# A change to a kernel

A Trainium2 kernel in raw Bass. Each change is traced through the code before it is run; then its result is given, and at the end why.

## The inputs

From the reference program:

~~~python
kernel_name = 'mk_conv_preact_d1_conv_nchw768_r2_e411df'
_drawn_inputs = setup_inputs
def setup_inputs(seed: int=0):
    np.random.seed(seed)
    _w = jnp.asarray
    def _rec_inputs():
        import jax
        import jax.numpy as jnp
        _gk = jax.random.key(seed)
        x = -0.0002221 + 1 * jax.random.normal(jax.random.fold_in(_gk, 1), (32, 384, 32, 32), jnp.float32)
        return x
    x = _rec_inputs()
    def _L0_conv_setup():
        import jax, jax.numpy as jnp
        import numpy as np
        DIM = 384
        HEADS = 12
        B, C, H, W = (32, DIM, 32, 32)
        key = jax.random.key(seed)
        k1, k2, k3, k4 = jax.random.split(key, 4)
        x = jax.random.normal(k1, (B, C, H, W), dtype=jnp.float32)
        scale = 1.0 / np.sqrt(DIM)
        qkv_w = jax.random.normal(k2, (DIM, DIM), dtype=jnp.float32) * scale
        temp = jnp.ones((HEADS, 1), dtype=jnp.float32)
        out_w = jax.random.normal(k3, (DIM, DIM), dtype=jnp.float32) * scale
        out_b = jax.random.normal(k4, (DIM,), dtype=jnp.float32) * 0.01
        return {'x': x, 'qkv_w': qkv_w, 'temp': temp, 'out_w': out_w, 'out_b': out_b}
    _L0_conv_all = _L0_conv_setup()
    _L0_conv_in = {k: v for k, v in _L0_conv_all.items() if k in ('qkv_w', 'temp', 'out_w', 'out_b')}
    del _L0_conv_all
    return {'x': x, 'L0_conv_qkv_w': _L0_conv_in['qkv_w'], 'L0_conv_temp': _L0_conv_in['temp'], 'L0_conv_out_w': _L0_conv_in['out_w'], 'L0_conv_out_b': _L0_conv_in['out_b']}
def setup_inputs(seed=0):
    import zlib
    import numpy as np
    out = dict(_drawn_inputs(seed))
    spreads = {'L0_conv_temp': (1.0, 0.6)}
    factors = {'L0_conv_out_b': 6.263}
    for name, (base, spread) in spreads.items():
        noise = np.random.default_rng([zlib.crc32(name.encode()), seed]).standard_normal(out[name].shape)
        drawn = base * np.exp(spread * noise) if base else spread * noise
        out[name] = jnp.asarray(drawn.astype(out[name].dtype))
    for name, factor in factors.items():
        out[name] = (out[name] * factor).astype(out[name].dtype)
    return out
~~~

## The kernel

This version passes the check below.

~~~python
from contextlib import ExitStack
import concourse.bass as bass
from concourse import mybir
ALU = mybir.AluOpType
ACT = mybir.ActivationFunctionType
F32 = mybir.dt.float32
F32R = mybir.dt.float32r
I32 = mybir.dt.int32
AX_X = mybir.AxisListType.X
P = 128
GROUPS = 32
GN_EPS = 1e-5
NORM_FLOOR = 1e-12
SUM_FLOOR = 1e-8
SLOTS = 4
BANK = 512
QUAD = 32
RSQRT_SEED = 0x5F3759DF
NEWTON = 3
GN_MEASURED, GN_AGGREGATED, GN_SPREAD, GN_STEPS = 1, 2, 5, 9 + 3 * NEWTON
HEADSUM_STEPS = 4
SM_SHIFTED, SM_PI, SM_PI_SUM, SM_STEPS = 3, 6, 7, 11
U_STEPS = 4
class Image:
    def __init__(self, number, slot):
        self.number, self.slot = number, slot % SLOTS
    def __add__(self, n):
        return Image(self.number + n, self.slot + n)
    def __sub__(self, n):
        return self + -n
    def follows(self, n):
        return not isinstance(self.number, int) or self.number >= n
    def counts(self, each, more=0):
        return self.number * each + more
    def of(self, dram):
        known = isinstance(self.number, int)
        return dram[self.number] if known else dram[bass.ds(self.number, 1)].squeeze(0)
FIRST = Image(0, 0)
def conv_attention(nc, x, qkv_w, temp, out_w, out_b, y):
    B, C, H, W = x.shape
    N = H * W
    HEADS = temp.shape[0]
    D = C // HEADS
    T = C // P
    HPT = P // D
    HALVES = N // BANK
    BLOCKS = N // P
    QUADS = P // QUAD
    PER_GROUP = C // GROUPS // T
    assert D == QUAD and T * P == C and HALVES * BANK == N and PER_GROUP * GROUPS == P
    x_img = x.rearrange("b (p t) h w -> b p (t h w)", t=T)
    y_img = y.rearrange("b (p t) h w -> b p (t h w)", t=T)
    with ExitStack() as ctx:
        def sb(name, shape, dt=F32):
            return ctx.enter_context(nc.sbuf_tensor(name, shape, dt))
        def pb(name, shape):
            return ctx.enter_context(nc.psum_tensor(name, shape, F32))
        def sem(name):
            return ctx.enter_context(nc.semaphore(name))
        X = sb("X", [P, SLOTS, T * N])
        XN = sb("XN", [P, T, N])
        XH = sb("XH", [P, T, N], F32R)
        XL = sb("XL", [P, T, N], F32R)
        WV = sb("WV", [P, 2, T, N])
        WS = sb("WS", [P, 2, T, N])
        UH = sb("UH", [P, T, N], F32R)
        UL = sb("UL", [P, T, N], F32R)
        W1H = sb("W1H", [P, T, C], F32R)
        W1L = sb("W1L", [P, T, C], F32R)
        W2H = sb("W2H", [P, T, C], F32R)
        W2L = sb("W2L", [P, T, C], F32R)
        identity = sb("identity", [P, P])
        group_mean = sb("group_mean", [P, P])
        head_mask = sb("head_mask", [P, T, QUAD])
        ones = sb("ones", [P, P])
        temp_row = sb("temp_row", [1, HEADS])
        temp_o = sb("temp_o", [P, T])
        bias = sb("bias", [P, T])
        stats = sb("stats", [P, T * HALVES, 6])
        part_mv = sb("part_mv", [P, 2])
        wait_cell = sb("wait_cell", [P, 1])
        gmean = sb("gmean", [P, 1])
        dmean = sb("dmean", [P, 1])
        spread = sb("spread", [P, 1])
        gvar = sb("gvar", [P, 1])
        seed = sb("seed", [P, 1])
        root = sb("root", [P, 1])
        root_t = sb("root_t", [P, 2])
        rstd = sb("rstd", [P, 2])
        shift = sb("shift", [P, 2])
        sumsq = sb("sumsq", [P, T])
        inv = sb("inv", [P, 3, T])
        headsum = sb("headsum", [P, T, QUAD])
        ST = sb("ST", [P, BLOCKS, QUAD])
        smax = sb("smax", [P, BLOCKS])
        SE = sb("SE", [P, BLOCKS, HEADS])
        EX = sb("EX", [P, BLOCKS, HEADS])
        ssum = sb("ssum", [P, BLOCKS])
        srec = sb("srec", [P, BLOCKS])
        PI = sb("PI", [P, HEADS, BLOCKS])
        pi_sum = sb("pi_sum", [P, HEADS])
        PIT = sb("PIT", [HEADS * BLOCKS, P])
        PIB = sb("PIB", [P, T, N])
        pick = sb("pick", [P, T, HEADS])
        pi_tot = sb("pi_tot", [P, 3, T])
        dots = sb("dots", [P, 3, T])
        pi_dram = nc.dram_tensor("pi", [HEADS, N], F32).ap()
        acc = pb("acc", [P, T, N])
        scores = pb("scores", [P, BANK])
        turned_pi = scores[0:HEADS * BLOCKS, N // QUADS:N // QUADS + P]
        small = pb("small", [P, BANK])
        gn_ps = small[:, 0:2]
        tot_ps = small[:, 16:16 + HEADS]
        temp_ps = scores[:, 0:HEADS]
        first_loaded = [sem(f"first_loaded_{t}") for t in range(T)]
        x_loaded = sem("x_loaded")
        y_stored = sem("y_stored")
        w1_loaded = sem("w1_loaded")
        w2_loaded = sem("w2_loaded")
        consts_loaded = sem("consts_loaded")
        masks_step = sem("masks_step")
        ones_set = sem("ones_set")
        temp_spread = sem("temp_spread")
        temp_kept = sem("temp_kept")
        weights_turned = sem("weights_turned")
        weights_hi = sem("weights_hi")
        weights_lo = sem("weights_lo")
        gn_step = sem("gn_step")
        gmean_done = sem("gmean_done")
        gvar_done = sem("gvar_done")
        xn_done = sem("xn_done")
        xh_done = sem("xh_done")
        xl_done = sem("xl_done")
        m1_done = sem("m1_done")
        squared = sem("squared")
        w_kept = sem("w_kept")
        headsum_step = sem("headsum_step")
        scores_done = sem("scores_done")
        sm_step = sem("sm_step")
        exp_done = sem("exp_done")
        pi_turned = sem("pi_turned")
        pi_kept = sem("pi_kept")
        pi_written = sem("pi_written")
        tot_done = sem("tot_done")
        pi_spread = [sem(f"pi_spread_{t}") for t in range(T)]
        u_step = sem("u_step")
        uh_done = sem("uh_done")
        ul_done = sem("ul_done")
        m2_done = sem("m2_done")
        y_done = sem("y_done")
        def turned(k):
            return acc[:, k // 2, (k % 2) * BANK:(k % 2) * BANK + C]
        raw_w1 = WV[:, 0].rearrange("p t n -> p (t n)")[:, 0:T * C].rearrange("p (t c) -> p t c", t=T)
        raw_w2 = WS[:, 0].rearrange("p t n -> p (t n)")[:, 0:T * C]
        def has(j):
            return not isinstance(j.number, int) or 0 <= j.number < B
        def norm_of(j):
            n = j.slot % 2
            return rstd[:, n:n + 1], shift[:, n:n + 1]
        def w_tile(j, t):
            return WV[:, j.slot % 2, t, :]
        def square_tile(j, t):
            return WS[:, j.slot % 2, t, :]
        def x_tile(j, t):
            return X[:, j.slot, t * N:(t + 1) * N]
        def pipeline(eng, step, first, last):
            loop_first, loop_end = 2, B - 2
            assert (loop_end - loop_first) % SLOTS == 0
            for i in range(first, loop_first):
                step(Image(i, i))
            with eng.Fori(loop_first, loop_end - SLOTS + 1, SLOTS) as i:
                for k in range(SLOTS):
                    step(Image(i + k, loop_first + k))
            for i in range(loop_end, last + 1):
                step(Image(i, i))
        block = ctx.enter_context(nc.Block())
        @block.sync
        def _(sp):
            def load(j):
                if has(j):
                    if j.follows(2):
                        sp.wait_ge(x_loaded, j.counts(16, -16))
                    sp.dma_start(X[:, j.slot, :], j.of(x_img)).then_inc(x_loaded, 16)
            for t in range(T):
                sp.dma_start(x_tile(FIRST, t), FIRST.of(x_img)[:, t * N:(t + 1) * N]).then_inc(first_loaded[t], 16)
            sp.dma_start(raw_w1, qkv_w.rearrange("(t p) c -> p t c", t=T)).then_inc(w1_loaded, 16)
            sp.dma_start(raw_w2, out_w.rearrange("(p t) o -> p (t o)", t=T)).then_inc(w2_loaded, 16)
            for j in range(1, SLOTS):
                load(Image(j, j))
            def store(j, t):
                if has(j):
                    sp.wait_ge(y_done, j.counts(T, t + 1))
                    sp.dma_start(j.of(y_img)[:, t * N:(t + 1) * N], x_tile(j, t)).then_inc(y_stored, 16)
            def spread_pi(j):
                if has(j):
                    sp.wait_ge(pi_kept, j.counts(1, 1))
                    sp.dma_start(pi_dram.rearrange("h (b n) -> (h b) n", n=P), PIT[:]).then_inc(pi_written, 16)
                    sp.wait_ge(pi_written, j.counts(16, 16))
                    for t in range(T):
                        sp.dma_start(PIB[:, t, :], pi_dram[t * HPT:(t + 1) * HPT].unsqueeze(1).to_broadcast([HPT, D, N]))\
                            .then_inc(pi_spread[t], 16)
            def step(i):
                store(i - 2, 2)
                if has(i - 2) and has(i + 2):
                    sp.wait_ge(y_stored, (i - 2).counts(T * 16, T * 16))
                    load(i + 2)
                spread_pi(i)
                store(i - 1, 0)
                store(i - 1, 1)
            pipeline(sp, step, 0, B + 1)
            sp.wait_ge(y_stored, B * T * 16)
        @block.gpsimd
        def _(pool):
            pool.memset(identity[:], 0.0).then_inc(masks_step, 1)
            pool.memset(group_mean[:], 1.0 / PER_GROUP).then_inc(masks_step, 1)
            pool.memset(head_mask[:], 1.0).then_inc(masks_step, 1)
            pool.wait_ge(masks_step, 3)
            groups = group_mean[:].rearrange("p (g k) -> p g k", k=PER_GROUP)
            pool.affine_select(out=identity[:], in_=identity[:], compare_op=ALU.not_equal, fill=1.0, base=0,
                               pattern=[[-1, P]], channel_multiplier=1).then_inc(masks_step, 1)
            pool.affine_select(out=groups, in_=groups, compare_op=ALU.is_ge, fill=0.0, base=0,
                               pattern=[[-PER_GROUP, GROUPS], [0, PER_GROUP]],
                               channel_multiplier=1).then_inc(masks_step, 1)
            pool.affine_select(out=head_mask[:], in_=head_mask[:], compare_op=ALU.is_ge, fill=0.0, base=0,
                               pattern=[[P, T], [-D, QUAD]], channel_multiplier=1).then_inc(masks_step, 1)
            pool.wait_ge(masks_step, 6)
            pool.affine_select(out=groups, in_=groups, compare_op=ALU.is_ge, fill=0.0, base=PER_GROUP - 1,
                               pattern=[[PER_GROUP, GROUPS], [0, PER_GROUP]],
                               channel_multiplier=-1).then_inc(masks_step, 1)
            pool.affine_select(out=head_mask[:], in_=head_mask[:], compare_op=ALU.is_ge, fill=0.0, base=D - 1,
                               pattern=[[-P, T], [D, QUAD]], channel_multiplier=-1).then_inc(masks_step, 1)
            def u_lo(j, t):
                if has(j):
                    pool.wait_ge(uh_done, j.counts(T, t + 1))
                    if j.follows(1):
                        pool.wait_ge(m2_done, j.counts(T))
                    pool.tensor_tensor(UL[:, t, :], w_tile(j, t), UH[:, t, :].bitcast(F32),
                                       ALU.subtract).then_inc(ul_done, 1)
            def x_lo(j, t):
                if has(j) and j.follows(1):
                    pool.wait_ge(xn_done, j.counts(T, t + 1))
                    pool.wait_ge(xh_done, j.counts(T, t + 1))
                    pool.wait_ge(m1_done, j.counts(T))
                    pool.tensor_tensor(XL[:, t, :], XN[:, t, :], XH[:, t, :].bitcast(F32),
                                       ALU.subtract).then_inc(xl_done, 1)
            def step(i):
                for t in range(T):
                    u_lo(i - 1, t)
                for t in range(T):
                    x_lo(i + 1, t)
            pipeline(pool, step, 0, B)
        @block.scalar
        def _(act):
            act.dma_start(temp_row[:], temp.rearrange("h a -> a h")).then_inc(consts_loaded, 16)
            act.dma_start(bias[:], out_b.rearrange("(p t) -> p t", t=T)).then_inc(consts_loaded, 16)
            for k in range(2 * T):
                act.wait_ge(weights_turned, k + 1)
                act.activation(W1H[:, k, :] if k < T else W2H[:, k - T, :], turned(k), ACT.Copy,
                               scale=1.0 if k < T else -1.0).then_inc(weights_hi, 1)
            def step(i):
                def u_hi(t):
                    j = i - 1
                    if has(j):
                        act.wait_ge(u_step, U_STEPS * j.counts(T, t + 1))
                        if j.follows(1):
                            act.wait_ge(m2_done, j.counts(T))
                        if j.follows(1):
                            act.wait_ge(ul_done, j.counts(T, t + 1 - T))
                        act.activation(UH[:, t, :], w_tile(j, t), ACT.Copy).then_inc(uh_done, 1)
                def square_w(t):
                    if has(i):
                        act.wait_ge(m1_done, i.counts(T, t + 1))
                        if i.follows(2):
                            act.wait_ge(u_step, U_STEPS * i.counts(T, t + 1 - 2 * T))
                            act.wait_ge(scores_done, i.counts(1, -1))
                        if i.follows(1):
                            act.wait_ge(headsum_step, i.counts(HEADSUM_STEPS))
                        act.activation(square_tile(i, t), acc[:, t, :], ACT.Square,
                                       accum_out=sumsq[:, t:t + 1]).then_inc(squared, 1)
                def keep_w(t):
                    if has(i):
                        act.wait_ge(m1_done, i.counts(T, t + 1))
                        if i.follows(2):
                            act.wait_ge(uh_done, i.counts(T, t + 1 - 2 * T))
                            act.wait_ge(ul_done, i.counts(T, t + 1 - 2 * T))
                        act.activation(w_tile(i, t), acc[:, t, :], ACT.Copy).then_inc(w_kept, 1)
                def normalise(t):
                    j = i + 1
                    if has(j) and j.follows(1):
                        rstd_j, shift_j = norm_of(j)
                        act.wait_ge(gn_step, j.counts(GN_STEPS, GN_STEPS))
                        act.wait_ge(xl_done, j.counts(T, t + 1 - T))
                        act.activation(XN[:, t, :], x_tile(j, t), ACT.Identity, bias=shift_j,
                                       scale=rstd_j).then_inc(xn_done, 1)
                def x_hi(t):
                    j = i + 1
                    if has(j):
                        rstd_j, shift_j = norm_of(j)
                        act.wait_ge(gn_step, j.counts(GN_STEPS, GN_STEPS))
                        if j.follows(1):
                            act.wait_ge(m1_done, j.counts(T))
                            act.wait_ge(xl_done, j.counts(T, t + 1 - T))
                        act.activation(XH[:, t, :], x_tile(j, t), ACT.Identity, bias=shift_j,
                                       scale=rstd_j).then_inc(xh_done, 1)
                def exponentials():
                    if has(i):
                        act.wait_ge(sm_step, i.counts(SM_STEPS, SM_SHIFTED))
                        act.activation(EX[:], SE[:], ACT.Exp).then_inc(exp_done, 1)
                def keep_pi():
                    if has(i):
                        act.wait_ge(pi_turned, i.counts(1, 1))
                        if i.follows(1):
                            act.wait_ge(pi_written, i.counts(16))
                        act.activation(PIT[:], turned_pi, ACT.Copy).then_inc(pi_kept, 1)
                square_w(0)
                keep_w(0)
                u_hi(0)
                square_w(1)
                u_hi(1)
                keep_w(1)
                u_hi(2)
                square_w(2)
                keep_w(2)
                normalise(0)
                x_hi(0)
                exponentials()
                normalise(1)
                keep_pi()
                x_hi(1)
                normalise(2)
                x_hi(2)
            pipeline(act, step, -1, B)
        @block.tensor
        def _(pe):
            def turn_weights(ks):
                columns1 = raw_w1.rearrange("p o (c k) -> p k o c", k=T)
                columns2 = raw_w2.rearrange("p (m o c) -> p o m c", m=T, o=T)
                for k in ks:
                    for m in range(T):
                        raw = columns1[:, k, m, :] if k < T else columns2[:, k - T, m, :]
                        last = pe.transpose(turned(k)[:, m * P:(m + 1) * P], raw, identity[:])
                    last.then_inc(weights_turned, 1)
            def term(out, m, left, right, n, k):
                w, r = left[n == 1], right[n == 2]
                for h in range(HALVES):
                    last = pe.matmul(out[:, h * BANK:(h + 1) * BANK], w[:, k, m * P:(m + 1) * P],
                                     r[:, k, h * BANK:(h + 1) * BANK], start=(n == 0 and k == 0),
                                     stop=(n == 2 and k == T - 1))
                return last
            def product(out, m, left, right, before, inside):
                order = [(n, k) for k in range(T) for n in (0, 1)] + [(2, k) for k in range(T)]
                for n, k in order:
                    before(n, k)
                    if (n, k) in inside:
                        inside[n, k]()
                    last = term(out, m, left, right, n, k)
                return last
            def first_product(i, t, inside):
                def before(n, k):
                    if t == 0 and n == 0:
                        pe.wait_ge(xh_done, i.counts(T, k + 1))
                    if t == 0 and n == 2:
                        pe.wait_ge(xl_done, i.counts(T, k + 1))
                if has(i):
                    if i.follows(2):
                        pe.wait_ge(y_done, i.counts(T, t + 1 - 2 * T))
                    elif i.follows(1):
                        pe.wait_ge(squared, i.counts(T, t + 1 - T))
                        pe.wait_ge(w_kept, i.counts(T, t + 1 - T))
                    product(acc[:, t, :], t, (W1H, W1L), (XH, XL), before, inside).then_inc(m1_done, 1)
            def second_product(j, t, inside):
                def before(n, k):
                    if t == 0 and n == 0:
                        pe.wait_ge(uh_done, j.counts(T, k + 1))
                    if t == 0 and n == 2:
                        pe.wait_ge(ul_done, j.counts(T, k + 1))
                if not has(j):
                    for other in inside.values():
                        other()
                    return
                pe.wait_ge(squared, (j + 1).counts(T, t + 1))
                pe.wait_ge(w_kept, (j + 1).counts(T, t + 1))
                product(acc[:, t, :], t, (W2H, W2L), (UH, UL), before, inside).then_inc(m2_done, 1)
            def last_product(j):
                for k in range(T):
                    last_k = k == T - 1
                    for n, t in [(n, t) for n in (0, 1) for t in range(T)] + [(2, t) for t in range(T)]:
                        if n == 0 and t == 0:
                            pe.wait_ge(uh_done, j.counts(T, k + 1))
                        if n == 2 and t == 0:
                            pe.wait_ge(ul_done, j.counts(T, k + 1))
                        if n == 0 and k == 0:
                            pe.wait_ge(y_done, j.counts(T, t + 1 - T))
                        last = term(acc[:, t, :], t, (W2H, W2L), (UH, UL), n, k)
                        if n == 2 and last_k:
                            last.then_inc(m2_done, 1)
            def group_means(j):
                if has(j):
                    if has(j - 2):
                        pe.wait_ge(sm_step, (j - 2).counts(SM_STEPS, SM_PI_SUM + 1))
                    pe.wait_ge(gn_step, j.counts(GN_STEPS, GN_AGGREGATED))
                    pe.matmul(gn_ps[:, 0:1], group_mean[:], part_mv[:, 0:1], start=True, stop=True).then_inc(gmean_done, 1)
            def group_variances(j):
                if has(j):
                    pe.wait_ge(gn_step, j.counts(GN_STEPS, GN_SPREAD))
                    pe.matmul(gn_ps[:, 1:2], group_mean[:], spread[:], start=True, stop=True).then_inc(gvar_done, 1)
            def head_sums(i):
                if not has(i):
                    return
                pe.wait_ge(headsum_step, i.counts(HEADSUM_STEPS, HEADSUM_STEPS))
                pe.wait_ge(squared, i.counts(T, T))
                if i.follows(1):
                    pe.wait_ge(sm_step, i.counts(SM_STEPS, 1 - SM_STEPS))
                if i.follows(1):
                    pe.wait_ge(pi_kept, i.counts(1))
                for t in range(T):
                    for q in range(QUADS):
                        block_q = square_tile(i, t).rearrange("p (b q r) -> p q b r", q=QUADS, r=QUAD)[:, q]
                        last = pe.matmul(scores[q * QUAD:(q + 1) * QUAD, 0:N // QUADS], headsum[:, t, :],
                                         block_q, start=(t == 0), stop=(t == T - 1))
                last.then_inc(scores_done, 1)
            def pi_sums(i):
                if has(i):
                    pe.wait_ge(sm_step, i.counts(SM_STEPS, SM_PI_SUM))
                    pe.matmul(tot_ps, ones[:], pi_sum[:], start=True, stop=True).then_inc(tot_done, 1)
            def turn_pi(i):
                if has(i):
                    pe.wait_ge(sm_step, i.counts(SM_STEPS, SM_PI))
                    pe.transpose(turned_pi, PI[:].rearrange("p h b -> p (h b)"), identity[:]).then_inc(pi_turned, 1)
            def step(i):
                if not has(i) and has(i - 1):
                    last_product(i - 1)
                    return
                def means(j):
                    return lambda: group_means(j)
                def variances(j):
                    return lambda: group_variances(j)
                early = {0: ({}, {(0, 0): means(i + 1)}, {(0, 0): variances(i + 1)}),
                         1: ({(2, 0): means(i + 1), (2, 1): variances(i + 1)}, {}, {})}.get(i.number if not i.follows(2) else None, ({}, {}, {}))
                for t in range(T):
                    first_product(i, t, early[t])
                second_product(i - 1, 0, {(2, 0): lambda: head_sums(i)})
                second_product(i - 1, 1, {(1, 1): lambda: turn_pi(i), (2, 0): lambda: pi_sums(i)})
                second_product(i - 1, 2, {(1, 1): means(i + 2), (2, 2): variances(i + 2)} if i.follows(1) else {})
            pe.wait_ge(masks_step, 8)
            group_means(FIRST)
            pe.wait_ge(w1_loaded, 16)
            turn_weights(range(T))
            group_variances(FIRST)
            pe.wait_ge(w2_loaded, 16)
            turn_weights(range(T, 2 * T))
            pe.wait_ge(consts_loaded, 32)
            pe.wait_ge(ones_set, 1)
            pe.matmul(temp_ps, ones[0:1, :], temp_row[0:1, :], start=True, stop=True).then_inc(temp_spread, 1)
            pe.wait_ge(weights_lo, 2 * T)
            pipeline(pe, step, 0, B)
        @block.vector
        def _(dve):
            def at_channels(out, per_head):
                return dve.tensor_tensor(out, head_mask[:, :, 0:HEADS],
                                         per_head.unsqueeze(1).to_broadcast([P, T, HEADS]), ALU.mult)
            dve.memset(ones[:], 1.0).then_inc(ones_set, 1)
            def weights_lower():
                for k in range(2 * T):
                    dve.wait_ge(weights_hi, k + 1)
                    hi, lo = (W1H[:, k, :], W1L[:, k, :]) if k < T else (W2H[:, k - T, :], W2L[:, k - T, :])
                    dve.scalar_tensor_tensor(lo, turned(k), 1.0 if k < T else -1.0, hi.bitcast(F32), ALU.mult,
                                             ALU.subtract).then_inc(weights_lo, 1)
                dve.wait_ge(temp_spread, 1)
                at_channels(pick[:], temp_ps).then_inc(temp_kept, 1)
                dve.wait_ge(temp_kept, 1)
                dve.tensor_reduce(temp_o[:], pick[:], AX_X, ALU.add).then_inc(temp_kept, 1)
            def chain(semaphore, base):
                done = [0]
                def link(instruction, follows=True):
                    done[0] += 1
                    instruction.then_inc(semaphore, 1)
                    if follows:
                        dve.wait_ge(semaphore, base + done[0])
                return link
            def group_stats(j, tiles):
                if not has(j):
                    return
                if j.follows(1):
                    dve.wait_ge(x_loaded, j.counts(16))
                for t in tiles:
                    if not j.follows(1):
                        dve.wait_ge(first_loaded[t], 16)
                    for h in range(HALVES):
                        last = dve.bn_stats(stats[:, t * HALVES + h, :], x_tile(j, t)[:, h * BANK:(h + 1) * BANK])
                    if t == T - 1:
                        last.then_inc(gn_step, 1)
            def group_moments(j):
                if not has(j):
                    return
                dve.wait_ge(gn_step, j.counts(GN_STEPS, GN_MEASURED))
                dve.memset(wait_cell[:], 0.0)
                dve.bn_aggr(part_mv[:], stats[:].rearrange("p k s -> p (k s)")).then_inc(gn_step, 1)
            def group_spread(j):
                if not has(j):
                    return
                link = chain(gn_step, j.counts(GN_STEPS, GN_AGGREGATED))
                dve.wait_ge(gmean_done, j.counts(1, 1))
                link(dve.tensor_copy(gmean[:], gn_ps[:, 0:1]))
                link(dve.tensor_tensor(dmean[:], part_mv[:, 0:1], gmean[:], ALU.subtract))
                link(dve.scalar_tensor_tensor(spread[:], dmean[:], dmean[:, 0:1], part_mv[:, 1:2], ALU.mult, ALU.add),
                     follows=False)
            def group_norm(j):
                if not has(j):
                    return
                link = chain(gn_step, j.counts(GN_STEPS, GN_SPREAD))
                rstd_j, shift_j = norm_of(j)
                dve.wait_ge(gvar_done, j.counts(1, 1))
                link(dve.tensor_scalar(gvar[:], gn_ps[:, 1:2], GN_EPS, None, ALU.add))
                link(dve.tensor_scalar(seed[:].bitcast(I32), gvar[:].bitcast(I32), 1, None, ALU.logical_shift_right))
                link(dve.tensor_scalar(root[:].bitcast(I32), seed[:].bitcast(I32), -1.0, float(RSQRT_SEED),
                                       ALU.mult, ALU.add))
                for n in range(NEWTON):
                    link(dve.scalar_tensor_tensor(root_t[:, 0:1], root[:], root[:, 0:1], gvar[:], ALU.mult, ALU.mult))
                    link(dve.tensor_scalar(root_t[:, 1:2], root_t[:, 0:1], -0.5, 1.5, ALU.mult, ALU.add))
                    if n == NEWTON - 1 and j.follows(2):
                        dve.wait_ge(xn_done, j.counts(T, -T))
                        dve.wait_ge(xh_done, j.counts(T, -T))
                    link(dve.tensor_tensor(rstd_j if n == NEWTON - 1 else root[:], root[:], root_t[:, 1:2], ALU.mult))
                link(dve.scalar_tensor_tensor(shift_j, gmean[:], -1.0, rstd_j, ALU.mult, ALU.mult), follows=False)
            def normalise_first():
                rstd_j, shift_j = norm_of(FIRST)
                dve.wait_ge(gn_step, GN_STEPS)
                for t in range(T):
                    dve.tensor_scalar(XN[:, t, :], x_tile(FIRST, t), rstd_j, shift_j, ALU.mult, ALU.add)\
                        .then_inc(xn_done, 1)
                    dve.wait_ge(xn_done, t + 1)
                    dve.wait_ge(xh_done, t + 1)
                    dve.tensor_tensor(XL[:, t, :], XN[:, t, :], XH[:, t, :].bitcast(F32), ALU.subtract)\
                        .then_inc(xl_done, 1)
            def head_sum_weights(j):
                if not has(j):
                    return
                link = chain(headsum_step, j.counts(HEADSUM_STEPS))
                dve.wait_ge(squared, j.counts(T, T))
                link(dve.tensor_scalar(inv[:, 0, :], sumsq[:], NORM_FLOOR ** 2, None, ALU.max))
                link(dve.reciprocal(inv[:, 1, :], inv[:, 0, :]))
                if not j.follows(1):
                    dve.wait_ge(temp_kept, 2)
                link(dve.tensor_tensor(inv[:, 2, :], inv[:, 1, :], temp_o[:], ALU.mult))
                if j.follows(1):
                    dve.wait_ge(scores_done, j.counts(1))
                link(dve.tensor_tensor(headsum[:], head_mask[:],
                                       inv[:, 2, :].unsqueeze(2).to_broadcast([P, T, QUAD]), ALU.mult), follows=False)
            def softmax_shift(j):
                if not has(j):
                    return
                link = chain(sm_step, j.counts(SM_STEPS))
                dve.wait_ge(scores_done, j.counts(1, 1))
                link(dve.transpose(ST[:].rearrange("p b h -> p (b h)"), scores[:, 0:N // QUADS]))
                link(dve.tensor_reduce(smax[:], ST[:, :, 0:HEADS], AX_X, ALU.max))
                link(dve.tensor_tensor(SE[:], ST[:, :, 0:HEADS],
                                       smax[:].unsqueeze(2).to_broadcast([P, BLOCKS, HEADS]), ALU.subtract),
                     follows=False)
            def softmax_divide(j):
                if not has(j):
                    return
                link = chain(sm_step, j.counts(SM_STEPS, SM_SHIFTED))
                dve.wait_ge(exp_done, j.counts(1, 1))
                link(dve.tensor_reduce(ssum[:], EX[:], AX_X, ALU.add))
                link(dve.reciprocal(srec[:], ssum[:]))
                if j.follows(1):
                    dve.wait_ge(pi_turned, j.counts(1))
                link(dve.tensor_tensor(PI[:].rearrange("p h b -> p b h"), EX[:], srec[:].unsqueeze(2).to_broadcast([P, BLOCKS, HEADS]), ALU.mult))
                if j.follows(1):
                    dve.wait_ge(tot_done, j.counts(1))
                link(dve.tensor_reduce(pi_sum[:], PI[:], AX_X, ALU.add), follows=False)
            def pi_totals(j):
                if not has(j):
                    return
                link = chain(sm_step, j.counts(SM_STEPS, SM_PI_SUM))
                dve.wait_ge(tot_done, j.counts(1, 1))
                link(at_channels(pick[:], tot_ps))
                link(dve.tensor_reduce(pi_tot[:, 0, :], pick[:], AX_X, ALU.add))
                link(dve.tensor_scalar(pi_tot[:, 1, :], pi_tot[:, 0, :], SUM_FLOOR, None, ALU.add))
                link(dve.reciprocal(pi_tot[:, 2, :], pi_tot[:, 1, :]))
            def weigh(j, t):
                if not has(j):
                    return
                link = chain(u_step, U_STEPS * j.counts(T, t))
                dve.wait_ge(pi_spread[t], j.counts(16, 16))
                dve.wait_ge(squared, j.counts(T, t + 1))
                dve.wait_ge(w_kept, j.counts(T, t + 1))
                dve.wait_ge(scores_done, j.counts(1, 1))
                link(dve.tensor_tensor_reduce(square_tile(j, t), PIB[:, t, :], square_tile(j, t), 1.0, 0.0, ALU.mult, ALU.add,
                                              dots[:, 0, t:t + 1]))
                link(dve.tensor_scalar(dots[:, 1, t:t + 1], dots[:, 0, t:t + 1], pi_tot[:, 2, t:t + 1], 1.0,
                                       ALU.mult, ALU.add))
                link(dve.reciprocal(dots[:, 2, t:t + 1], dots[:, 1, t:t + 1]))
                link(dve.scalar_tensor_tensor(w_tile(j, t), w_tile(j, t), dots[:, 2, t:t + 1], PIB[:, t, :], ALU.mult,
                                              ALU.mult), follows=False)
            def finish(j, t):
                if not has(j):
                    return
                dve.wait_ge(m2_done, j.counts(T, t + 1))
                dve.scalar_tensor_tensor(x_tile(j, t), acc[:, t, :], bias[:, t:t + 1], x_tile(j, t),
                                         ALU.add, ALU.add).then_inc(y_done, 1)
            def step(i):
                weigh(i - 1, 0)
                finish(i - 2, 2)
                weigh(i - 1, 1)
                weigh(i - 1, 2)
                if i.follows(0):
                    group_norm(i + 1)
                head_sum_weights(i)
                group_stats(i + 2, [0])
                softmax_shift(i)
                softmax_divide(i)
                group_stats(i + 2, range(1, T))
                group_moments(i + 2)
                finish(i - 1, 0)
                pi_totals(i)
                finish(i - 1, 1)
                group_spread(i + 2)
            group_stats(FIRST, range(T))
            group_moments(FIRST)
            group_spread(FIRST)
            group_norm(FIRST)
            weights_lower()
            normalise_first()
            pipeline(dve, step, -1, B + 1)
_INS = ["x", "L0_conv_qkv_w", "L0_conv_temp", "L0_conv_out_w", "L0_conv_out_b"]
def kernel(**inputs):
    import numpy as _np
    import concourse.bacc as _bacc
    from concourse import mybir as _mybir
    from concourse.bass_utils import run_bass_kernel_spmd as _run
    nc = _bacc.Bacc("TRN2", target_bir_lowering=False, num_devices=1)
    arrays, args = {}, []
    for name in _INS:
        a = _np.ascontiguousarray(inputs[name])
        arrays[f"in_{name}"] = a
        args.append(nc.dram_tensor(f"in_{name}", a.shape, _mybir.dt.from_np(a.dtype), kind="ExternalInput").ap())
    shape = arrays["in_x"].shape
    args.append(nc.dram_tensor("out_y", shape, _mybir.dt.float32, kind="ExternalOutput").ap())
    conv_attention(nc, *args)
    r = _run(nc, [arrays], core_ids=[0])
    return r.results[0]["out_y"]
~~~

## The check

Each version is built for the chip and then run in the instruction-level simulator with its race detector on. The run must end, and the outputs must be finite and agree with the reference within bounds. A version can fail by a data race, a semaphore race, a deadlock, NaN or inf, wrong values, a read of memory that it has not written, or a refusal by the build. The simulator fills memory that was never written with NaN and refuses most reads of bytes that still belong to an earlier tile. The race detector takes semaphore waits and drains, with what follows from them, as order. Queue order serves between TensorE's matmuls and transposes, except in the row-tile case below; on another engine it does not order a compute instruction's write after an earlier compute instruction's read, whatever the distance. It also counts as data races, when nothing orders them, two engines on one PSUM bank and 32-partition quadrant, reads included; two matmuls from different row tiles of one tiling mode into one bank and quadrant; and two Pool instructions in which different Q7 cores both read or both write the same 16 partitions, the cores being counted from each operand's start partition. A wait on an engine's compute instruction covers its earlier compute instructions. Most reads of SBUF or PSUM bytes last written under another tensor's name are refused, padding included.

## Change 1, to the kernel above

~~~diff
--- before.py
+++ after.py
@@ -17,7 +17,7 @@
 QUAD = 32
 RSQRT_SEED = 0x5F3759DF
 NEWTON = 3
-GN_MEASURED, GN_AGGREGATED, GN_SPREAD, GN_STEPS = 1, 2, 5, 9 + 3 * NEWTON
+GN_MEASURED, GN_AGGREGATED, GN_VARIANCES, GN_STEPS = 1, 2, 8, 12 + 3 * NEWTON
 HEADSUM_STEPS = 4
 SM_SHIFTED, SM_PI, SM_PI_SUM, SM_STEPS = 3, 6, 7, 11
 U_STEPS = 4
@@ -70,24 +70,26 @@
         W2H = sb("W2H", [P, T, C], F32R)
         W2L = sb("W2L", [P, T, C], F32R)
         identity = sb("identity", [P, P])
-        group_mean = sb("group_mean", [P, P])
         head_mask = sb("head_mask", [P, T, QUAD])
         ones = sb("ones", [P, P])
         temp_row = sb("temp_row", [1, HEADS])
         temp_o = sb("temp_o", [P, T])
         bias = sb("bias", [P, T])
         stats = sb("stats", [P, T * HALVES, 6])
-        part_mv = sb("part_mv", [P, 2])
         wait_cell = sb("wait_cell", [P, 1])
-        gmean = sb("gmean", [P, 1])
-        dmean = sb("dmean", [P, 1])
-        spread = sb("spread", [P, 1])
-        gvar = sb("gvar", [P, 1])
-        seed = sb("seed", [P, 1])
-        root = sb("root", [P, 1])
-        root_t = sb("root_t", [P, 2])
-        rstd = sb("rstd", [P, 2])
-        shift = sb("shift", [P, 2])
+        part_mv = sb("part_mv", [P, 2, QUAD])
+        turned_mv = sb("turned_mv", [P, 2, QUAD])
+        gsum = sb("gsum", [P, QUAD // PER_GROUP])
+        dmean = sb("dmean", [P, QUAD])
+        dmean2 = sb("dmean2", [P, QUAD])
+        spread = sb("spread", [P, QUAD])
+        gvarsum = sb("gvarsum", [P, QUAD // PER_GROUP])
+        gvar = sb("gvar", [P, QUAD // PER_GROUP])
+        seed = sb("seed", [P, QUAD // PER_GROUP])
+        root = sb("root", [P, QUAD // PER_GROUP])
+        root_t = sb("root_t", [P, 2, QUAD // PER_GROUP])
+        turned_norm = sb("turned_norm", [P, 2, QUAD])
+        norm = sb("norm", [P, 2, 2, QUAD])
         sumsq = sb("sumsq", [P, T])
         inv = sb("inv", [P, 3, T])
         headsum = sb("headsum", [P, T, QUAD])
@@ -109,8 +111,7 @@
         scores = pb("scores", [P, BANK])
         turned_pi = scores[0:HEADS * BLOCKS, N // QUADS:N // QUADS + P]
         small = pb("small", [P, BANK])
-        gn_ps = small[:, 0:2]
-        tot_ps = small[:, 16:16 + HEADS]
+        tot_ps = small[:, 0:HEADS]
         temp_ps = scores[:, 0:HEADS]
         first_loaded = [sem(f"first_loaded_{t}") for t in range(T)]
         x_loaded = sem("x_loaded")
@@ -126,8 +127,6 @@
         weights_hi = sem("weights_hi")
         weights_lo = sem("weights_lo")
         gn_step = sem("gn_step")
-        gmean_done = sem("gmean_done")
-        gvar_done = sem("gvar_done")
         xn_done = sem("xn_done")
         xh_done = sem("xh_done")
         xl_done = sem("xl_done")
@@ -155,8 +154,7 @@
         def has(j):
             return not isinstance(j.number, int) or 0 <= j.number < B
         def norm_of(j):
-            n = j.slot % 2
-            return rstd[:, n:n + 1], shift[:, n:n + 1]
+            return norm[:, j.slot % 2, 0, 0:1], norm[:, j.slot % 2, 1, 0:1]
         def w_tile(j, t):
             return WV[:, j.slot % 2, t, :]
         def square_tile(j, t):
@@ -212,21 +210,13 @@
         @block.gpsimd
         def _(pool):
             pool.memset(identity[:], 0.0).then_inc(masks_step, 1)
-            pool.memset(group_mean[:], 1.0 / PER_GROUP).then_inc(masks_step, 1)
             pool.memset(head_mask[:], 1.0).then_inc(masks_step, 1)
-            pool.wait_ge(masks_step, 3)
-            groups = group_mean[:].rearrange("p (g k) -> p g k", k=PER_GROUP)
+            pool.wait_ge(masks_step, 2)
             pool.affine_select(out=identity[:], in_=identity[:], compare_op=ALU.not_equal, fill=1.0, base=0,
                                pattern=[[-1, P]], channel_multiplier=1).then_inc(masks_step, 1)
-            pool.affine_select(out=groups, in_=groups, compare_op=ALU.is_ge, fill=0.0, base=0,
-                               pattern=[[-PER_GROUP, GROUPS], [0, PER_GROUP]],
-                               channel_multiplier=1).then_inc(masks_step, 1)
             pool.affine_select(out=head_mask[:], in_=head_mask[:], compare_op=ALU.is_ge, fill=0.0, base=0,
                                pattern=[[P, T], [-D, QUAD]], channel_multiplier=1).then_inc(masks_step, 1)
-            pool.wait_ge(masks_step, 6)
-            pool.affine_select(out=groups, in_=groups, compare_op=ALU.is_ge, fill=0.0, base=PER_GROUP - 1,
-                               pattern=[[PER_GROUP, GROUPS], [0, PER_GROUP]],
-                               channel_multiplier=-1).then_inc(masks_step, 1)
+            pool.wait_ge(masks_step, 4)
             pool.affine_select(out=head_mask[:], in_=head_mask[:], compare_op=ALU.is_ge, fill=0.0, base=D - 1,
                                pattern=[[-P, T], [D, QUAD]], channel_multiplier=-1).then_inc(masks_step, 1)
             def u_lo(j, t):
@@ -355,7 +345,7 @@
                         inside[n, k]()
                     last = term(out, m, left, right, n, k)
                 return last
-            def first_product(i, t, inside):
+            def first_product(i, t):
                 def before(n, k):
                     if t == 0 and n == 0:
                         pe.wait_ge(xh_done, i.counts(T, k + 1))
@@ -367,7 +357,7 @@
                     elif i.follows(1):
                         pe.wait_ge(squared, i.counts(T, t + 1 - T))
                         pe.wait_ge(w_kept, i.counts(T, t + 1 - T))
-                    product(acc[:, t, :], t, (W1H, W1L), (XH, XL), before, inside).then_inc(m1_done, 1)
+                    product(acc[:, t, :], t, (W1H, W1L), (XH, XL), before, {}).then_inc(m1_done, 1)
             def second_product(j, t, inside):
                 def before(n, k):
                     if t == 0 and n == 0:
@@ -394,16 +384,6 @@
                         last = term(acc[:, t, :], t, (W2H, W2L), (UH, UL), n, k)
                         if n == 2 and last_k:
                             last.then_inc(m2_done, 1)
-            def group_means(j):
-                if has(j):
-                    if has(j - 2):
-                        pe.wait_ge(sm_step, (j - 2).counts(SM_STEPS, SM_PI_SUM + 1))
-                    pe.wait_ge(gn_step, j.counts(GN_STEPS, GN_AGGREGATED))
-                    pe.matmul(gn_ps[:, 0:1], group_mean[:], part_mv[:, 0:1], start=True, stop=True).then_inc(gmean_done, 1)
-            def group_variances(j):
-                if has(j):
-                    pe.wait_ge(gn_step, j.counts(GN_STEPS, GN_SPREAD))
-                    pe.matmul(gn_ps[:, 1:2], group_mean[:], spread[:], start=True, stop=True).then_inc(gvar_done, 1)
             def head_sums(i):
                 if not has(i):
                     return
@@ -431,22 +411,14 @@
                 if not has(i) and has(i - 1):
                     last_product(i - 1)
                     return
-                def means(j):
-                    return lambda: group_means(j)
-                def variances(j):
-                    return lambda: group_variances(j)
-                early = {0: ({}, {(0, 0): means(i + 1)}, {(0, 0): variances(i + 1)}),
-                         1: ({(2, 0): means(i + 1), (2, 1): variances(i + 1)}, {}, {})}.get(i.number if not i.follows(2) else None, ({}, {}, {}))
                 for t in range(T):
-                    first_product(i, t, early[t])
+                    first_product(i, t)
                 second_product(i - 1, 0, {(2, 0): lambda: head_sums(i)})
                 second_product(i - 1, 1, {(1, 1): lambda: turn_pi(i), (2, 0): lambda: pi_sums(i)})
-                second_product(i - 1, 2, {(1, 1): means(i + 2), (2, 2): variances(i + 2)} if i.follows(1) else {})
-            pe.wait_ge(masks_step, 8)
-            group_means(FIRST)
+                second_product(i - 1, 2, {})
+            pe.wait_ge(masks_step, 5)
             pe.wait_ge(w1_loaded, 16)
             turn_weights(range(T))
-            group_variances(FIRST)
             pe.wait_ge(w2_loaded, 16)
             turn_weights(range(T, 2 * T))
             pe.wait_ge(consts_loaded, 32)
@@ -460,6 +432,7 @@
                 return dve.tensor_tensor(out, head_mask[:, :, 0:HEADS],
                                          per_head.unsqueeze(1).to_broadcast([P, T, HEADS]), ALU.mult)
             dve.memset(ones[:], 1.0).then_inc(ones_set, 1)
+            dve.memset(part_mv[:], 0.0).then_inc(ones_set, 1)
             def weights_lower():
                 for k in range(2 * T):
                     dve.wait_ge(weights_hi, k + 1)
@@ -495,34 +468,46 @@
                     return
                 dve.wait_ge(gn_step, j.counts(GN_STEPS, GN_MEASURED))
                 dve.memset(wait_cell[:], 0.0)
-                dve.bn_aggr(part_mv[:], stats[:].rearrange("p k s -> p (k s)")).then_inc(gn_step, 1)
-            def group_spread(j):
+                dve.bn_aggr(part_mv[:, :, 0], stats[:].rearrange("p k s -> p (k s)")).then_inc(gn_step, 1)
+            def over_groups(row):
+                return row.rearrange("p (g k) -> p g k", k=PER_GROUP)
+            def to_partitions(row):
+                return row.unsqueeze(2).to_broadcast([P, QUAD // PER_GROUP, PER_GROUP])
+            def group_variances(j):
                 if not has(j):
                     return
                 link = chain(gn_step, j.counts(GN_STEPS, GN_AGGREGATED))
-                dve.wait_ge(gmean_done, j.counts(1, 1))
-                link(dve.tensor_copy(gmean[:], gn_ps[:, 0:1]))
-                link(dve.tensor_tensor(dmean[:], part_mv[:, 0:1], gmean[:], ALU.subtract))
-                link(dve.scalar_tensor_tensor(spread[:], dmean[:], dmean[:, 0:1], part_mv[:, 1:2], ALU.mult, ALU.add),
-                     follows=False)
+                dve.wait_ge(gn_step, j.counts(GN_STEPS, GN_AGGREGATED))
+                link(dve.transpose(turned_mv[:].rearrange("p k q -> p (k q)"), part_mv[:].rearrange("p k q -> p (k q)")))
+                link(dve.tensor_reduce(gsum[:], over_groups(turned_mv[:, 0, :]), AX_X, ALU.add))
+                link(dve.scalar_tensor_tensor(over_groups(dmean[:]), to_partitions(gsum[:]), 1.0 / PER_GROUP,
+                                              over_groups(turned_mv[:, 0, :]), ALU.mult, ALU.subtract))
+                link(dve.tensor_tensor(dmean2[:], dmean[:], dmean[:], ALU.mult))
+                link(dve.tensor_tensor(spread[:], dmean2[:], turned_mv[:, 1, :], ALU.add))
+                link(dve.tensor_reduce(gvarsum[:], over_groups(spread[:]), AX_X, ALU.add), follows=False)
             def group_norm(j):
                 if not has(j):
                     return
-                link = chain(gn_step, j.counts(GN_STEPS, GN_SPREAD))
-                rstd_j, shift_j = norm_of(j)
-                dve.wait_ge(gvar_done, j.counts(1, 1))
-                link(dve.tensor_scalar(gvar[:], gn_ps[:, 1:2], GN_EPS, None, ALU.add))
+                link = chain(gn_step, j.counts(GN_STEPS, GN_VARIANCES))
+                dve.wait_ge(gn_step, j.counts(GN_STEPS, GN_VARIANCES))
+                link(dve.tensor_scalar(gvar[:], gvarsum[:], 1.0 / PER_GROUP, GN_EPS, ALU.mult, ALU.add))
                 link(dve.tensor_scalar(seed[:].bitcast(I32), gvar[:].bitcast(I32), 1, None, ALU.logical_shift_right))
                 link(dve.tensor_scalar(root[:].bitcast(I32), seed[:].bitcast(I32), -1.0, float(RSQRT_SEED),
                                        ALU.mult, ALU.add))
                 for n in range(NEWTON):
-                    link(dve.scalar_tensor_tensor(root_t[:, 0:1], root[:], root[:, 0:1], gvar[:], ALU.mult, ALU.mult))
-                    link(dve.tensor_scalar(root_t[:, 1:2], root_t[:, 0:1], -0.5, 1.5, ALU.mult, ALU.add))
-                    if n == NEWTON - 1 and j.follows(2):
-                        dve.wait_ge(xn_done, j.counts(T, -T))
-                        dve.wait_ge(xh_done, j.counts(T, -T))
-                    link(dve.tensor_tensor(rstd_j if n == NEWTON - 1 else root[:], root[:], root_t[:, 1:2], ALU.mult))
-                link(dve.scalar_tensor_tensor(shift_j, gmean[:], -1.0, rstd_j, ALU.mult, ALU.mult), follows=False)
+                    link(dve.scalar_tensor_tensor(root_t[:, 0, :], root[:], -0.5, root[:], ALU.mult, ALU.mult))
+                    link(dve.tensor_tensor(root_t[:, 1, :], root_t[:, 0, :], gvar[:], ALU.mult))
+                    if n < NEWTON - 1:
+                        link(dve.scalar_tensor_tensor(root[:], root_t[:, 1, :], 1.5, root[:], ALU.add, ALU.mult))
+                link(dve.scalar_tensor_tensor(over_groups(turned_norm[:, 0, :]), to_partitions(root_t[:, 1, :]), 1.5,
+                                              to_partitions(root[:]), ALU.add, ALU.mult))
+                link(dve.scalar_tensor_tensor(over_groups(turned_norm[:, 1, :]), to_partitions(gsum[:]),
+                                              -1.0 / PER_GROUP, over_groups(turned_norm[:, 0, :]), ALU.mult, ALU.mult))
+                if j.follows(2):
+                    dve.wait_ge(xn_done, j.counts(T, -T))
+                    dve.wait_ge(xh_done, j.counts(T, -T))
+                link(dve.transpose(norm[:, j.slot % 2].rearrange("p k q -> p (k q)"),
+                                   turned_norm[:].rearrange("p k q -> p (k q)")), follows=False)
             def normalise_first():
                 rstd_j, shift_j = norm_of(FIRST)
                 dve.wait_ge(gn_step, GN_STEPS)
@@ -616,10 +601,11 @@
                 finish(i - 1, 0)
                 pi_totals(i)
                 finish(i - 1, 1)
-                group_spread(i + 2)
+                group_variances(i + 2)
             group_stats(FIRST, range(T))
+            dve.wait_ge(ones_set, 2)
             group_moments(FIRST)
-            group_spread(FIRST)
+            group_variances(FIRST)
             group_norm(FIRST)
             weights_lower()
             normalise_first()
~~~

### Trace

1. The diff, hunk by hunk.
- Constants: `GN_VARIANCES` = 8 replaces `GN_SPREAD` = 5; `GN_STEPS` goes from 9 + 9 = 18 to 12 + 9 = 21.
- SBUF: `group_mean` goes; `part_mv` becomes [128, 2, 32]; `turned_mv`, `gsum`, `dmean2`, `gvarsum`, `turned_norm` and `norm` [128, 2, 2, 32] are new; `rstd` and `shift` go.
- PSUM: `gn_ps` goes; `tot_ps` starts at column 0 of `small`.
- Semaphores `gmean_done` and `gvar_done` go.
- `norm_of` returns column 0 of two `norm` rows.
- Pool: the `group_mean` masks go; thresholds are 2, 4 and 5 on `masks_step`.
- PE: both group matmuls and their `inside` hooks go.
- DVE: a memset of `part_mv` raises `ones_set`; `group_variances` and `group_norm` are rewritten with 32x32 transposes; startup waits `ones_set` >= 2.

2. Pool masks. Two memsets give 2, two selects give 4, the last `head_mask` select gives 5. The PE waits `masks_step` 5. These counts agree.

3. Is `part_mv` fully written before its first transpose? The memset covers all 64 columns, `dve.wait_ge(ones_set, 2)` precedes the first `bn_aggr`, and that writes `part_mv[:, :, 0]`, two elements at stride 32. The rest stays 0.0. The PE's `ones_set` >= 1 needs only the first memset, issued first on the in-order DVE. Closed.

4. Are the layout and arithmetic right? `PER_GROUP` = 384 / 32 / 3 = 4, so a quadrant holds 8 whole groups. The transpose puts partition 32a+q's mean at `turned_mv[32a, 0, q]` and its variance at `turned_mv[32a, 1, q]`. `gsum` is [128, 8]; `dmean` = gsum/4 - mean, whose square matches the old one. `gvar` = gvarsum/4 + 1e-5. Newton: t0 = -0.5 r², t1 = t0·gvar, r = (t1 + 1.5)·r, the usual form. Rows other than 32a hold zeros, so `gvar` = 1e-5 there and all is finite. The last transpose returns rstd and shift to column 0 of each block. The values are right once every write has landed.

5. Operand rules. All new operands are fp32 or the existing int32 bitcasts in SBUF, starting at partition 0. The two transposes are [128, 64], multiples of 32 on both axes. The `to_broadcast` inputs are stepped reads only. Nothing here touches PSUM. Closed.

6. Count `gn_step` for image 0. `bn_stats` last: 1. `bn_aggr`: 2. `group_variances`: transpose 3, reduce 4, `dmean` 5, `dmean2` 6, `spread` 7, `gvarsum` 8. That meets `GN_VARIANCES` = 8.
`group_norm`: `gvar` 9, `seed` 10, `root` 11. Trip n = 0: 12, 13, 14. Trip n = 1: 15, 16, 17. Trip n = 2 skips the root update: 18, 19. `turned_norm[:, 0, :]`: 20. `turned_norm[:, 1, :]`: 21. The transpose into `norm`: 22.
The constant says 21. Recounted as a formula: 8 + 3 + (3·3 - 1) + 3 = 22. The disagreement is real: an image adds 22 and every base assumes 21.

7. Who relies on 21? ACT's first pass, `step(-1)`, reaches `x_hi(0)` with j = 0: `act.wait_ge(gn_step, j.counts(GN_STEPS, GN_STEPS))` is `gn_step` >= 21. The guards under `j.follows(1)` do not apply. It then reads `norm[:, 0, 0, 0:1]` and `norm[:, 0, 1, 0:1]` as scale and bias. Value 21 comes from the `turned_norm[:, 1, :]` instruction; the writer of `norm` is the one after it, which raises 22.

8. Does another chain order ACT's read after that transpose? ACT's earlier waits are `weights_turned` 1 to 6, raised by PE transposes. Those follow `masks_step` 5, the weight DMAs and queue order; none waits on a DVE instruction after the memsets. `weights_lo`, `temp_kept` and `xn_done` are not waited on by ACT before `x_hi(0)`. So a DVE write of `norm` and an ACT read of it have no order between them. Late weights may make the bytes good in time, but between these two instructions the detector counts only waits and drains, with what follows from them, not timing.

9. DVE's own read in `normalise_first` also waits 21. Before it, `weights_lower` ends in a wait on `temp_kept` >= 1, whose instruction follows the transpose on DVE; a wait covers earlier ones. That read is ordered, by luck of position.

10. Image 1. Actual value at start 22. `group_moments(1)` waits `gn_step` >= 21 + 1 = 22, already met by image 0's transpose, while the last `bn_stats` raises 23. `bn_aggr` then reads `stats` with only the `wait_cell` memset between. The check credits only waits and drains here, so this read-after-write on DVE is unordered too. Each chain link of image 1 likewise waits one increment short: `group_variances(1)` bases on 23, while its transpose raises 25 and the following reduce waits for 24. The drift grows by one an image: for image 2 the base is 42 against 44 reached, and for image 31 it is 651 against 682.

11. Could this hang, or be a semaphore race instead? The actual count always exceeds the target, so no wait starves. All increments of `gn_step` come from DVE in one stream, and none clears it. A threshold met by a fixed earlier increment is too weak a wait rather than an ambiguous one.

12. Other removed waits. The `gn_ps` guard on `sm_step` protected only the removed matmuls. `tot_ps` now begins at column 0, still in `small`. Each `pi_sums(i)` waits `sm_step` at `SM_PI_SUM` of image i, past all 11 steps of image i-1, including the read of `tot_ps`. `gsum` is read by `group_norm(i+1)` before `group_variances(i+2)` rewrites it. `turned_norm` rewrites follow later chain waits in issue terms, weakened by the drift.

13. Weighing. The constant 21 against 22 increments is certain. First met is ACT's unordered read of `norm` against DVE's transpose in image 0; the `stats` read of image 1 follows. A read of unwritten `norm` or stale values would need an unlucky schedule, while the missing order stands on every schedule. The forecast is a data race.

Verdict before the run: it fails with a data race (chance of passing: 3 in 100).

### Result

The version failed with a data race.

~~~text
RaceCondition: Single-core race (core 0)
READ(norm) without proper synchronization with prior op WRITE(norm) which is DVE instruction #30, but this READ is only synchronized with DVE instructions through #29.
Prior Instruction I-2648 : DVE StreamTranspose wait:S[gn_step]>=21 out=[dt.float32@norm_set:[[128, 128], [1, 64]]] in=[dt.float32@turned_norm_set:[[64, 128], [1, 64]]]  update:S[gn_step]++1
Current Instruction I-578 : ACT Activation wait:S[gn_step]>=21 out=[dt.float32r@XH_set:[[3072, 128], [1, 1024]]] in=[dt.float32@X_set:[[12288, 128], [1, 1024]], dt.float32@norm_set+32:[[128, 128], [1, 1]], dt.float32@norm_set:[[128, 128], [1, 1]], 0] func=ActivationFunctionType.Identity  update:S[xh_done]++1
~~~

## Trying a fix

Steps 6 and 7 found this: the message's DVE StreamTranspose into `norm`, #30, raises `gn_step` to 22, while the ACT read of `norm` waits only for 21 and so covers DVE through #29. `GN_STEPS` must count 22.

~~~diff
--- before.py
+++ after.py
@@ -18,5 +18,5 @@
 RSQRT_SEED = 0x5F3759DF
 NEWTON = 3
-GN_MEASURED, GN_AGGREGATED, GN_VARIANCES, GN_STEPS = 1, 2, 8, 12 + 3 * NEWTON
+GN_MEASURED, GN_AGGREGATED, GN_VARIANCES, GN_STEPS = 1, 2, 8, 13 + 3 * NEWTON
 HEADSUM_STEPS = 4
 SM_SHIFTED, SM_PI, SM_PI_SUM, SM_STEPS = 3, 6, 7, 11
~~~

With 13 + 9 = 22, ACT's wait covers the transpose into `norm`, and every later image starts its bases at the count really reached, which also closes the `stats` reads. No wait exceeds its producer's increments, so starvation is not expected. `norm` reuse keeps its `xn_done` and `xh_done` guards. What remains is a second fault hidden by the early stop, perhaps from the removed PE waits; the recount of those found none. Chance of passing: 90 in 100.

The patched version passed the check.

The run confirms that a count of 22 satisfies the check for all 32 images; the patched version was not run on a chip. The patch cures the fault: the waits now name the transpose that writes `norm`, and later bases match the increments. It gives up no part of the change, and any overlap it removes was unsafe. Dropping one counted link would also have needed a waiting place for its result, so the constant is the plainer place.

## Why change 1 failed

The deciding rule, from the check, is that a wait covers an engine's instructions only up to the increment it names. Before the change 5 + 3 + 9 + 1 made 18, equal to `GN_STEPS`, so the wait named the last write of the chain.

On a chip. The fault is there too (not run): in the code the wait is met before the transpose completes, and the slip grows by one an image. For image 21 the wait is 462, which image 20's last increment already meets, so `gn_step` does not hold ACT back from an old `norm`.

The trace in hindsight. The forecast was right, and steps 6 to 8 decided it. One statement is false. Step 11, "the actual count always exceeds the target": image 0's chain waits are met exactly, for example the first transpose raises 3 and its link waits for 3. Its conclusion that no wait starves still holds. The second fault, in step 10 (`group_moments(1)` waiting for 22 while the last `bn_stats` raises 23), is absent from the patched version: there the wait is 23. The passing run also bears out steps 3, 5 and 12 for the checker: the `part_mv` memset, the new operands and `tot_ps` at column 0.

To carry over. When a change adds, removes or merges links in a semaphore chain whose per-image total is a hand-written constant, count every increment of one image, including the last one with `follows=False`, and compare it with the constant before checking the waits that rest on it, on the same engine or on others.
